# A change to a kernel

A Trainium2 kernel in raw Bass. Each change is traced through the code before it is run; then its result is given, and at the end why.

## The inputs

From the reference program:

~~~python
kernel_name = 'mk_seq_postln_d1_jaxref_r4_68da40'
~~~

The reference program's inputs, by name, type and shape:

~~~text
L0_attn_x: float32 [8, 2048, 256]
L0_attn_q_w: float32 [256, 256]
L0_attn_q_b: float32 [256]
L0_attn_k_w: float32 [256, 256]
L0_attn_k_b: float32 [256]
L0_attn_v_w: float32 [256, 256]
L0_attn_v_b: float32 [256]
L0_attn_conv_w: float32 [256, 1, 3]
L0_attn_conv_b: float32 [256]
L0_attn_out_w: float32 [256, 256]
L0_attn_out_b: float32 [256]
L0_ffn_ln_gamma: float32 [256]
L0_ffn_ln_beta: float32 [256]
L0_ffn_fc1_q: int32 [256, 1024]
L0_ffn_fc1_scales: float32 [2, 1024]
L0_ffn_fc1_bias: float32 [1024]
L0_ffn_fc2_q: int32 [1024, 256]
L0_ffn_fc2_scales: float32 [8, 256]
L0_ffn_fc2_bias: float32 [256]
~~~

## The kernel

This version passes the check below. Parts that the changes do not touch are left out, as marked.

~~~python
from contextlib import ExitStack
import concourse.bass as bass
from concourse import mybir
F32 = mybir.dt.float32
F32R = mybir.dt.float32r
I32 = mybir.dt.int32
ALU = mybir.AluOpType
ACT = mybir.ActivationFunctionType
AX = mybir.AxisListType
P = 128
B, N, C = 8, 2048, 256
H, D = 16, 16
NK = N // 2
F = 1024
QB = 512
NB = B * N // QB
BPB = N // QB
CC = C // P
FC = F // P
TT = QB // P
KB = QB // 2
KT = NK // P
G = 4
HG = H // G
KMAX = 3 * D
VC = 2 * D
STEPS = G * KT
LEAD = 12
EPS = 1e-5
QB_C, KB_C, VB_C, CB_C, GA_C, BE_C, CW_C, B1_C = 0, 2, 4, 6, 8, 10, 12, 18
NCOLS = B1_C + FC
OB_R, B2_R, S1_R, S2_R = 0, C, 2 * C, 2 * C + CC * F
NROWS = S2_R + FC * C
def build_layer(nc, x, wq_t, wk_t, wv_t, wo_t, w1_q, w2_q, cols, rows, out):
    x_blk = x.rearrange("(n t p) c -> n p t c", t=TT, p=P)
    out_blk = out.rearrange("(n t p) c -> n p t c", t=TT, p=P)
    scratch = lambda name, shape: nc.dram_tensor(name, shape, F32, kind="Internal").ap()
    q_hi_d, q_lo_d = scratch("q_hi_d", [NB, C, QB]), scratch("q_lo_d", [NB, C, QB])
    k_hi_d, k_lo_d = scratch("k_hi_d", [B, C, NK]), scratch("k_lo_d", [B, C, NK])
    v_d = scratch("v_d", [B, NK, H * VC])
    o_d = scratch("o_d", [NB, H, VC, QB])
    rden_d = scratch("rden_d", [NB, H, QB])
    with ExitStack() as whole:
        keep = lambda name, shape, dt=F32: whole.enter_context(nc.sbuf_tensor(name, shape, dt))
        col = keep("col", [P, NCOLS])
        ident = keep("ident", [P, P])
        wo = keep("wo", [P, CC, C])
        w1_hi, w1_lo = keep("w1_hi", [P, CC, F], F32R), keep("w1_lo", [P, CC, F], F32R)
        w2_hi, w2_lo = keep("w2_hi", [P, FC, C], F32R), keep("w2_lo", [P, FC, C], F32R)
        b1, b1_half = keep("b1", [P, FC]), keep("b1_half", [P, FC])
        ob = keep("ob", [P, TT, C])
        b2_half = keep("b2_half", [P, TT, C])
        qb_scaled = keep("qb_scaled", [P, CC])
        minus_half = keep("minus_half", [P, TT])
        with ExitStack() as until_finish:
            room = lambda name, shape, dt=F32: until_finish.enter_context(nc.sbuf_tensor(name, shape, dt))
            wq, wk, wv = (room(n, [P, CC, C]) for n in ("wq", "wk", "wv"))
            q_s = [room(f"q_s{g}", [P, HG, QB], F32R) for g in range(G)]
            k_s = [room(f"k_s{g}", [P, 2, NK], F32R) for g in range(G)]
            v_s = [room(f"v_s{g}", [P, KT, HG, VC]) for g in range(G)]
            q_loaded = [until_finish.enter_context(nc.semaphore(f"q_loaded{g}")) for g in range(G)]
            kv_loaded = [until_finish.enter_context(nc.semaphore(f"kv_loaded{g}")) for g in range(G)]
# ... lines 63 to 66 left out
def stage(nc):
    ctx = ExitStack()
    sb = lambda name, shape, dt=F32: ctx.enter_context(nc.sbuf_tensor(name, shape, dt))
    ps = lambda name, shape: ctx.enter_context(nc.psum_tensor(name, shape, F32))
    sem = lambda name: ctx.enter_context(nc.semaphore(name))
    return ctx, sb, ps, sem
def load_q(sp, e, n, g):
    for h in range(2):
        for r, src in enumerate((e["q_hi_d"], e["q_hi_d"], e["q_lo_d"])):
            heads = src[n][g * HG * D:(g + 1) * HG * D, :].rearrange("(a h d) t -> h d a t", h=2, d=D)
            at = h * KMAX + r * D
            sp.dma_start(e["q_s"][g][at:at + D, h::2, :].bitcast(F32), heads[h]).then_inc(e["q_loaded"][g], 16)
def load_kv(sp, e, b, g):
    for h in range(2):
        for r, src in enumerate((e["k_hi_d"], e["k_lo_d"], e["k_hi_d"])):
            heads = src[b][g * HG * D:(g + 1) * HG * D, :].rearrange("(a h d) t -> h d a t", h=2, d=D)
            at = h * KMAX + r * D
            sp.dma_start(e["k_s"][g][at:at + D, :, :].bitcast(F32), heads[h]).then_inc(e["kv_loaded"][g], 16)
    vs = e["v_d"][b].rearrange("(t p) c -> p t c", p=P)[:, :, g * HG * VC:(g + 1) * HG * VC]
    sp.dma_start(e["v_s"][g][:, :, :, :].rearrange("p t h c -> p t (h c)"), vs).then_inc(e["kv_loaded"][g], 16)
def setup(nc, e):
    col, ident, wo, b1, b1_half, ob, b2_half = (e[k] for k in ("col", "ident", "wo", "b1", "b1_half", "ob", "b2_half"))
    qb_scaled, minus_half = e["qb_scaled"], e["minus_half"]
    ctx, sb, ps, sem = stage(nc)
    with ctx:
# ... lines 92 to 99 left out
        small_loaded, w1_loaded, w2_loaded, wo_loaded, wqkv_loaded = (
            sem(n) for n in ("small_loaded", "w1_loaded", "w2_loaded", "wo_loaded", "wqkv_loaded"))
        consts, masked, vb_up, bias_up, filled = (sem(n) for n in ("consts", "masked", "vb_up", "bias_up", "filled"))
        w1_up, w2_up, scaled, full_up, hi_up, b1_done = (
            sem(n) for n in ("w1_up", "w2_up", "w2_scaled", "full_up", "w_hi_up", "b1_done"))
        FH = FC // 2
# ... lines 106 to 109 left out
        def _(sp):
            by_row = lambda a: a.rearrange("(a p) n -> p a n", p=P)
            sp.dma_start(col[:, :], e["cols"]).then_inc(small_loaded, 16)
            sp.dma_start(w1_int[:, :, :], by_row(e["w1_q"])).then_inc(w1_loaded, 16)
            for c in range(CC):
                scales = e["rows"][:, S1_R + c * F:S1_R + (c + 1) * F]
                sp.dma_start(w1_s[:, c, :], scales.to_broadcast([P, F])).then_inc(w1_loaded, 16)
            sp.dma_start(row[:, :], e["rows"][:, 0:S1_R]).then_inc(small_loaded, 16)
            sp.dma_start(w2_int[:, :, :], by_row(e["w2_q"])).then_inc(w2_loaded, 16)
            for k in (0, FH):
                scales = e["rows"][:, S2_R + k * C:S2_R + (k + FH) * C]
                sp.dma_start(w2_s[:, k:k + FH, :].rearrange("p a n -> p (a n)"), scales.to_broadcast([P, FH * C]))\
                    .then_inc(w2_loaded, 16)
            sp.dma_start(wo[:, :, :], by_row(e["wo_t"])).then_inc(wo_loaded, 16)
            for name in ("wq", "wk", "wv"):
                sp.dma_start(e[name][:, :, :], by_row(e[name + "_t"])).then_inc(wqkv_loaded, 16)
            sp.wait_ge(wqkv_loaded, 3 * 16)
        @block.gpsimd
        def _(pool):
            pool.memset(ones[:, :], 1.0).then_inc(consts, 1)
            pool.memset(half[:, :], 0.5).then_inc(consts, 1)
            pool.memset(minus_half[:, :], -0.5).then_inc(consts, 1)
            pool.memset(ident[:, :], 0.0).then_inc(masked, 1)
            pool.wait_ge(masked, 1)
            pool.affine_select(out=ident[:, :], in_=ident[:, :], compare_op=ALU.not_equal, fill=1.0, base=0,
                               pattern=[[-1, P]], channel_multiplier=1).then_inc(masked, 1)
            for i, (full, hi, lo) in enumerate(pieces):
                pool.wait_ge(hi_up, i + 1)
                pool.tensor_tensor(lo, full, hi.bitcast(F32), ALU.subtract)
        @block.scalar
        def _(act):
            act.wait_ge(w2_loaded, 3 * 16)
            for k in (0, FH):
                nc.scalar.activation(w2_s[:, k:k + FH, :], w2_s[:, k:k + FH, :], ACT.Copy, scale=0.25)\
                    .then_inc(scaled, 1)
        @block.tensor
        def _(pe):
            pe.wait_ge(consts, 3)
            pe.wait_ge(small_loaded, 2 * 16)
            pe.matmul(b2_ps[:, :], half[:, :], row[:, B2_R:B2_R + C], start=True, stop=True).then_inc(bias_up, 1)
            pe.wait_ge(w1_up, CC)
            for f in range(FC):
                for c in range(CC):
                    last = pe.matmul(b1_ps[:, f:f + 1], w1_f[:, c, f * P:(f + 1) * P], col[:, BE_C + c:BE_C + c + 1],
                                     start=c == 0, stop=c == CC - 1)
            last.then_inc(b1_done, 1)
            pe.wait_ge(vb_up, CC)
            pe.wait_ge(wo_loaded, 16)
            for c in range(CC):
                pe.matmul(ob_ps[:, :], vb_wide[:, c, :], wo[:, c, :], start=c == 0, stop=False)
            pe.matmul(ob_ps[:, :], ones[0:1, :], row[:, OB_R:OB_R + C], start=False, stop=True).then_inc(bias_up, 1)
        @block.vector
        def _(dve):
            dve.wait_ge(consts, 3)
            dve.wait_ge(small_loaded, 2 * 16)
            for c in range(CC):
                dve.tensor_scalar(vb_wide[:, c, :], ones[:, :], col[:, VB_C + c:VB_C + c + 1], None,
                                  ALU.mult).then_inc(vb_up, 1)
            dve.tensor_scalar(qb_scaled[:, :], col[:, QB_C:QB_C + CC], float(D) ** -0.5, None, ALU.mult)
            dve.wait_ge(w1_loaded, (1 + CC) * 16)
            for c in range(CC):
                dve.scalar_tensor_tensor(out=w1_f[:, c, :], in0=w1_int[:, c, :], scalar=-128.0, in1=w1_s[:, c, :],
                                         op0=ALU.add, op1=ALU.mult).then_inc(w1_up, 1)
            for c in range(CC):
                dve.wait_ge(w1_up, c + 1)
                dve.tensor_scalar(w1_g[:, c, :], w1_f[:, c, :], col[:, GA_C + c:GA_C + c + 1], None,
                                  ALU.mult).then_inc(full_up, 1)
            for c in range(CC):
                dve.wait_ge(full_up, c + 1)
                dve.tensor_copy(pieces[c][1], pieces[c][0]).then_inc(hi_up, 1)
            for i, k in enumerate((0, FH)):
                dve.wait_ge(scaled, i + 1)
                dve.scalar_tensor_tensor(out=w2_f[:, k:k + FH, :], in0=w2_int[:, k:k + FH, :], scalar=-128.0,
                                         in1=w2_s[:, k:k + FH, :], op0=ALU.add, op1=ALU.mult).then_inc(full_up, 1)
            for i in range(CC, CC + 2):
                dve.wait_ge(full_up, i + 1)
                dve.tensor_copy(pieces[i][1], pieces[i][0]).then_inc(hi_up, 1)
            for g in range(G):
                dve.memset(e["k_s"][g][2 * KMAX:P, :, :].bitcast(F32), 1.0)
                dve.memset(e["q_s"][g][:, :, :].bitcast(F32), 0.0)
            dve.wait_ge(bias_up, 2)
            dve.tensor_copy(b2_half[:, :, :], b2_ps[:, :].unsqueeze(1).to_broadcast([P, TT, C]))
            dve.tensor_copy(ob[:, :, :], ob_ps[:, :].unsqueeze(1).to_broadcast([P, TT, C]))
            dve.wait_ge(b1_done, 1)
            dve.tensor_tensor(b1[:, :], b1_ps[:, :], col[:, B1_C:B1_C + FC], ALU.add).then_inc(filled, 1)
            dve.wait_ge(filled, 1)
            dve.tensor_scalar(b1_half[:, :], b1[:, :], 0.5, None, ALU.mult)
def project(nc, e):
    x_blk, col, ident, wq, wk, wv, qb_scaled = (
        e[k] for k in ("x_blk", "col", "ident", "wq", "wk", "wv", "qb_scaled"))
    q_hi_d, q_lo_d, k_hi_d, k_lo_d, v_d = (e[k] for k in ("q_hi_d", "q_lo_d", "k_hi_d", "k_lo_d", "v_d"))
    ctx, sb, ps, sem = stage(nc)
    with ctx:
        two = range(2)
# ... lines 204 to 217 left out
        x_loaded = [sem(f"x_loaded{j}") for j in range(BPB)]
        stored = [sem(f"stored{i}") for i in two]
        turned, xt_up, edge_up, acc_up, conv_up = (sem(n) for n in ("turned", "xt_up", "edge_up", "acc_up", "conv_up"))
        q_mm, k_mm, v_mm = sem("q_mm"), sem("k_mm"), sem("v_mm")
# ... lines 222 to 224 left out
        ST = 5 * 16
# ... lines 226 to 236 left out
        def _(sp):
            def load(b, j):
                sp.dma_start(x_in[j][:, :, :], x_blk[BPB * b + j]).then_inc(x_loaded[j], 16)
            def store(b, j):
                m, i = BPB * b + j, j % 2
                done = 2 * m + 5
                sp.wait_ge(lo_up, done)
                sp.wait_ge(v_up, done)
                sp.wait_ge(begun, 1)
                by_row = lambda a: a.rearrange("(c p) n -> p c n", p=P)
                sp.dma_start(by_row(q_hi_d[m]), q_hi[i][:, :, :].bitcast(F32)).then_inc(stored[i], 16)
                sp.dma_start(by_row(q_lo_d[m]), q_lo[i][:, :, :].bitcast(F32)).then_inc(stored[i], 16)
                keys = slice(j * KB, (j + 1) * KB)
                sp.dma_start(by_row(k_hi_d[b])[:, :, keys], k_hi[i][:, :, :].bitcast(F32)).then_inc(stored[i], 16)
                sp.dma_start(by_row(k_lo_d[b])[:, :, keys], k_lo[i][:, :, :].bitcast(F32)).then_inc(stored[i], 16)
                sp.dma_start(by_row(v_d[b][keys, :]), v_f[i][:, :, :, :].rearrange("p t h c -> p t (h c)"))\
                    .then_inc(stored[i], 16)
            sp.sem_inc(begun, 1)
            for given in (edge_up, conv_up, k_up, *stored):
                sp.sem_inc(given, 1)
            sp.sem_inc(v_mm, 2)
            sp.sem_inc(q_mm, 1 + CC)
            sp.sem_inc(lo_up, 3)
            sp.sem_inc(v_up, 3)
            for j in range(BPB):
                load(0, j)
            with sp.Fori(0, B - 1) as b:
                for j in range(BPB):
                    sp.wait_ge(turned, CC * (BPB * b + j + 1))
                    sp.wait_ge(begun, 1)
                    load(b + 1, j)
                    store(b, j)
            for j in range(BPB):
                if j == 0:
                    for i in two:
                        sp.wait_ge(stored[i], 1 + ST * BPB // 2)
                load_kv(sp, e, 0, j)
                load_q(sp, e, 0, j)
                store(B - 1, j)
            for i in two:
                sp.wait_ge(stored[i], 1 + ST * NB // 2)
        @block.tensor
        def _(pe):
            def turn(b, j):
                m, i = BPB * b + j, j % 2
                pe.wait_ge(x_loaded[j % BPB], 16 * (b + j // BPB + 1))
                for c in range(CC):
                    pe.wait_ge(xt_up, CC * m + c + 1)
                    for t in range(TT):
                        last = pe.transpose(xt_ps[c][:, t * P:(t + 1) * P], x_in[j % BPB][:, t, c * P:(c + 1) * P],
                                            ident[:, :])
                    last.then_inc(turned, 1)
            def products(b, j):
                m, i = BPB * b + j, j % 2
                pe.wait_ge(xt_up, CC * m + 2 * CC)
                for h in range(CC):
                    pe.wait_ge(q_up, CC * m + h + 1)
                    for c in range(CC):
                        last = pe.matmul(q_ps[h][:, :], wq[:, c, h * P:(h + 1) * P], x_t[i][:, c, 1:QB + 1],
                                         start=c == 0, stop=c == CC - 1)
                    last.then_inc(q_mm, 1)
                pe.wait_ge(conv_up, 1 + CC * m + CC)
                pe.wait_ge(k_up, 1 + CC * m)
                for h in range(CC):
                    for c in range(CC):
                        last = pe.matmul(k_ps[:, h, :], wk[:, c, h * P:(h + 1) * P], conv[i][:, c, :],
                                         start=c == 0, stop=c == CC - 1)
                last.then_inc(k_mm, 1)
                pe.wait_ge(v_up, 3 + 2 * m)
                for t in range(KB // P):
                    for c in range(CC):
                        last = pe.matmul(v_ps[:, t, :], conv[i][:, c, t * P:(t + 1) * P], wv[:, c, :],
                                         start=c == 0, stop=c == CC - 1)
                last.then_inc(v_mm, 1)
            turn(0, 0)
            each_block(pe, turn, products)
        @block.scalar
        def _(act):
            def turned_out(b, j):
                m, i = BPB * b + j, j % 2
                act.wait_ge(q_mm, 1 + CC * m)
                act.wait_ge(edge_up, 1 + m)
                for c in range(CC):
                    act.wait_ge(turned, CC * m + c + 1)
                    nc.scalar.activation(x_t[i][:, c, 1:QB + 1], xt_ps[c][:, :], ACT.Copy).then_inc(xt_up, 1)
            def products_out(b, j):
                m, i = BPB * b + j, j % 2
                act.wait_ge(lo_up, 1 + 2 * m)
                for h in range(CC):
                    act.wait_ge(q_mm, 1 + CC * m + h + 1 + CC)
                    nc.scalar.activation(q_f[i][:, h, :], q_ps[h][:, :], ACT.Identity,
                                         bias=qb_scaled[:, h:h + 1], scale=float(D) ** -0.5).then_inc(q_up, 1)
                act.wait_ge(k_mm, m + 1)
                for h in range(CC):
                    nc.scalar.activation(k_f[i][:, h, :], k_ps[:, h, :], ACT.Identity,
                                         bias=col[:, KB_C + h:KB_C + h + 1]).then_inc(k_up, 1)
                act.wait_ge(stored[i], 1 + BPB * ST // 2 * b + ST * (j // 2))
                act.wait_ge(v_mm, 1 + m + 2)
                nc.scalar.activation(v_f[i][:, :, :, 0:D], v_ps[:, :, :].rearrange("p t (h d) -> p t h d", h=H),
                                     ACT.Copy).then_inc(v_up, 2)
            act.sem_inc(xt_up, CC)
            act.sem_inc(q_up, CC)
            act.wait_ge(ones_up, 2)
            turned_out(0, 0)
            each_block(act, turned_out, products_out)
        @block.vector
        def _(dve):
            def convolve(b, j):
                m, i = BPB * b + j, j % 2
                dve.wait_ge(conv_up, 1 + CC * m)
                if j % BPB == 0:
                    dve.memset(x_t[i][:, :, 0:1], 0.0).then_inc(edge_up, 1)
                else:
                    dve.tensor_copy(x_t[i][:, :, 0:1], x_t[1 - i][:, :, QB:QB + 1]).then_inc(edge_up, 1)
                dve.wait_ge(edge_up, 1 + m + 1)
                dve.wait_ge(v_mm, 1 + m)
                dve.wait_ge(xt_up, CC * m + 2 * CC)
                w = lambda c, k: col[:, CW_C + 3 * c + k:CW_C + 3 * c + k + 1]
                for c in range(CC):
                    dve.tensor_scalar(acc[0][:, c, :], x_t[i][:, c, 0:QB:2], w(c, 0), col[:, CB_C + c:CB_C + c + 1],
                                      ALU.mult, ALU.add).then_inc(acc_up, 1)
                for c in range(CC):
                    dve.wait_ge(acc_up, 2 * CC * m + c + 1)
                    dve.scalar_tensor_tensor(out=acc[1][:, c, :], in0=x_t[i][:, c, 1:QB:2], scalar=w(c, 1),
                                             in1=acc[0][:, c, :], op0=ALU.mult, op1=ALU.add).then_inc(acc_up, 1)
                for c in range(CC):
                    dve.wait_ge(acc_up, 2 * CC * m + CC + c + 1)
                    dve.scalar_tensor_tensor(out=conv[i][:, c, :], in0=x_t[i][:, c, 2:QB + 1:2], scalar=w(c, 2),
                                             in1=acc[1][:, c, :], op0=ALU.mult, op1=ALU.add).then_inc(conv_up, 1)
            def upper_halves(b, j):
                m, i = BPB * b + j, j % 2
                dve.wait_ge(stored[i], 1 + BPB * ST // 2 * b + ST * (j // 2))
                dve.wait_ge(q_up, CC * m + 2 * CC)
                dve.tensor_copy(q_hi[i][:, :, :], q_f[i][:, :, :]).then_inc(hi_up, 1)
                dve.wait_ge(k_up, 1 + CC * m + CC)
                dve.tensor_copy(k_hi[i][:, :, :], k_f[i][:, :, :]).then_inc(hi_up, 1)
            convolve(0, 0)
            each_block(dve, convolve, upper_halves)
        @block.gpsimd
        def _(pool):
            for i in two:
                pool.memset(v_f[i][:, :, :, :], 1.0).then_inc(ones_up, 1)
            with pool.Fori(0, B) as b:
                for j in range(BPB):
                    m, i = BPB * b + j, j % 2
                    pool.wait_ge(stored[i], 1 + BPB * ST // 2 * b + ST * (j // 2))
                    pool.wait_ge(hi_up, 2 * m + 1)
                    pool.tensor_tensor(q_lo[i][:, :, :], q_f[i][:, :, :], q_hi[i][:, :, :].bitcast(F32),
                                       ALU.subtract).then_inc(lo_up, 1)
                    pool.wait_ge(hi_up, 2 * m + 2)
                    pool.tensor_tensor(k_lo[i][:, :, :], k_f[i][:, :, :], k_hi[i][:, :, :].bitcast(F32),
                                       ALU.subtract).then_inc(lo_up, 1)
def attention(nc, e):
    o_d, ident, q_s, k_s, v_s, q_loaded, kv_loaded = (
        e[k] for k in ("o_d", "ident", "q_s", "k_s", "v_s", "q_loaded", "kv_loaded"))
    ctx, sb, ps, sem = stage(nc)
    with ctx:
        two, groups = range(2), range(G)
        RING = 3
        probs = [sb(f"probs{i}", [P, HG, QB]) for i in two]
        half_max = [sb(f"half_max{i}", [P, TT * HG, 2]) for i in two]
        neg_max = [sb(f"neg_max{i}", [P, TT * HG]) for i in two]
        max_row = [sb(f"max_row{i}", [TT * HG, P], F32R) for i in two]
        o_sb = [sb(f"o_sb{i}", [P, QB]) for i in two]
        score_ps = [ps(f"score_ps{i}", [P, 2, QB]) for i in two]
        spare_ps = [ps(f"spare_ps{i}", [P, QB]) for i in range(RING)]
        pv_ps = ps("pv_ps", [P, QB])
        m_loaded = [sem(f"m_loaded{g}") for g in groups]
        o_stored = [sem(f"o_stored{i}") for i in two]
        first_mm, first_used, maxed, turned, row_up = (
            sem(n) for n in ("first_mm", "first_used", "maxed", "max_turned", "row_up"))
        scored, exped, pv_done, o_up = (sem(n) for n in ("scored", "exped", "pv_done", "o_up"))
        begun = sem("sp_begun2")
        QL, KVL, ML, OS = 6 * 16, 7 * 16, 16, 16
        half_rows = range(2)
        TURN = (2 * KT - LEAD) % KT
        def bank(s, u):
            return spare_ps[(4 * s + u + (s - TURN - 1 + KT) // KT) % RING]
        assert (4 * STEPS + G) % RING == 0
        block = ctx.enter_context(nc.Block())
        @block.sync
        def _(sp):
            def load_max(n, g):
                sp.wait_ge(row_up, 1 + G * n + g + 1)
                sp.wait_ge(begun, 1)
                last_rows = q_s[g][P - 1:P, :, :].rearrange("p h (t q) -> p (h t) q", t=TT)
                sp.dma_start(last_rows.bitcast(F32), max_row[g % 2][:, :].bitcast(F32))\
                    .then_inc(m_loaded[g], 16)
            def one_block(n, refill, next_kv):
                for g in groups:
                    if g + 1 < G:
                        load_max(n, g + 1)
                    elif refill:
                        load_max(n + 1, 0)
                    if refill:
                        if next_kv is None:
                            sp.wait_ge(scored, 2 * (STEPS * n + KT * (g + 1)))
                        else:
                            sp.wait_ge(pv_done, STEPS * n + KT * (g + 1) + 2)
                            sp.wait_ge(begun, 1)
                            load_kv(sp, e, next_kv, g)
                            sp.wait_ge(kv_loaded[g], KVL * (next_kv + 1))
                        sp.wait_ge(begun, 1)
                        load_q(sp, e, n + 1, g)
                    sp.wait_ge(o_up, 1 + G * n + g + 1)
                    sp.wait_ge(begun, 1)
                    heads = o_d[n][g * HG:(g + 1) * HG, :, :].rearrange("h c t -> (h c) t")
                    sp.dma_start(heads, o_sb[g % 2][:, :]).then_inc(o_stored[g % 2], 16)
            sp.sem_inc(begun, 1)
            for given in (*o_stored, *m_loaded, o_up, row_up):
                sp.sem_inc(given, 1)
            load_max(0, 0)
            with sp.Fori(0, B - 1) as b:
                for j in range(BPB):
                    one_block(BPB * b + j, True, b + 1 if j == BPB - 1 else None)
            for j in range(BPB):
                one_block(BPB * (B - 1) + j, j < BPB - 1, None)
            for i in two:
                sp.wait_ge(o_stored[i], 1 + OS * NB * G // 2)
        @block.tensor
        def _(pe):
            def first(n, part, u):
                g, r = part // KT % G, part % KT
                n1 = n + part // STEPS
                if r == 0 and u == 0:
                    pe.wait_ge(q_loaded[g], QL * (n1 + 1))
                    if isinstance(n1, int) and n1 == 0:
                        pe.wait_ge(kv_loaded[g], KVL)
                t, a, h, keys = r // 2, r % 2, u % 2, u // 2
                s = part - LEAD
                if s % KT == TURN + 1 and u == RING - 1 and s > TURN - KT:
                    pe.wait_ge(row_up, 1 + G * n + (s - TURN - 1 + KT) // KT + 1)
                else:
                    near = s % KT == TURN + 1 and u < RING - 1
                    pe.wait_ge(first_used, 4 * (STEPS * n + part) + u + 1 + near)
                pe.matmul(bank(s, u)[:, :], q_s[g][0:P - 1, 2 * a + h, t * P:(t + 1) * P],
                          k_s[g][0:P - 1, a, keys * 512:(keys + 1) * 512], start=True, stop=True)\
                    .then_inc(first_mm, 1)
            def turn_max(n, s, more):
                g = (s - TURN) // KT + 1
                pe.wait_ge(maxed, G * n + g + 1)
                pe.wait_ge(first_used, 4 * STEPS * n + (4 * (s + LEAD) + 2 if more else 4 * STEPS) + RING)
                pe.transpose(bank(s, 4)[0:TT * HG, 0:P], neg_max[g % 2][:, :], ident[:, :]).then_inc(turned, 1)
            def scores(n, s, a):
                n, s = (n + 1, 0) if s == STEPS else (n, s)
# ... lines 482 to 485 left out
                for h in half_rows:
                    last = pe.matmul(score_ps[a][:, h, :], k_s[g][:, a, t * P:(t + 1) * P],
                                     q_s[g][:, 2 * a + h, :], start=True, stop=True)
                last.then_inc(scored, 1)
            def weigh(n, s):
# ... lines 491 to 494 left out
                for h in range(HG):
                    last = pe.matmul(pv_ps[h * VC:(h + 1) * VC, :], v_s[g][:, t, h, :], probs[s % 2][:, h, :],
                                     start=t == 0, stop=t == KT - 1)
                last.then_inc(pv_done, 1)
            def one_block(n, more):
                for s in range(STEPS):
                    ahead = more or s + LEAD < STEPS
                    follow = more or s + 1 < STEPS
                    if ahead:
                        first(n, s + LEAD, 0)
                    if follow:
                        scores(n, s + 1, 0)
                    if ahead:
                        first(n, s + LEAD, 1)
                    if follow:
                        scores(n, s + 1, 1)
                    if ahead:
                        first(n, s + LEAD, 2)
                    weigh(n, s)
                    if ahead:
                        first(n, s + LEAD, 3)
                    if s % KT == TURN and (more or s + KT < STEPS):
                        turn_max(n, s, more or s + LEAD < STEPS)
            pe.sem_inc(first_used, RING)
            pe.sem_inc(exped, 2)
            for part in range(LEAD):
                for u in range(4):
                    first(0, part, u)
                if part - LEAD == TURN - KT:
                    turn_max(0, part - LEAD, True)
            scores(0, 0, 0)
            scores(0, 0, 1)
            with pe.Fori(0, NB - 1) as n:
                one_block(n, True)
            one_block(NB - 1, False)
        @block.scalar
        def _(act):
            def exps(n, s):
                n, s = (n + 1, 0) if s == STEPS else (n, s)
                k = STEPS * n + s
                for a in range(2):
                    if a == 0:
                        act.wait_ge(pv_done, k + 1)
                    act.wait_ge(scored, 2 * k + a + 1)
                    nc.scalar.activation(probs[s % 2][:, 2 * a:2 * a + 2, :], score_ps[a][:, :, :], ACT.Exp)\
                        .then_inc(exped, 1)
            def one_block(n, more):
                for s in range(STEPS):
                    if more or s + 1 < STEPS:
                        exps(n, s + 1)
                    if s % KT == KT - 1:
                        g = s // KT
                        act.wait_ge(o_stored[g % 2], 1 + OS * 2 * n + OS * (g // 2))
                        act.wait_ge(pv_done, STEPS * n + s + 1 + 2)
                        nc.scalar.activation(o_sb[g % 2][:, :], pv_ps[:, :], ACT.Copy).then_inc(o_up, 1)
            act.sem_inc(pv_done, 2)
            exps(0, 0)
            with act.Fori(0, NB - 1) as n:
                one_block(n, True)
            one_block(NB - 1, False)
        @block.vector
        def _(dve):
            def maxima(n, part):
                g, r = part // KT % G, part % KT
                t, a = r // 2, r % 2
                for u in range(4):
                    h, keys = u % 2, u // 2
                    i = 4 * (STEPS * n + part) + u
                    dve.wait_ge(first_mm, i + 1)
                    c = (2 * a + h) * TT + t
                    dve.reduce_max(half_max[g % 2][:, c, keys:keys + 1], bank(part - LEAD, u)[:, :], AX.X)\
                        .then_inc(first_used, 1)
                if r == KT - 1:
                    dve.wait_ge(first_used, 4 * (STEPS * n + part + 1) + RING)
                    dve.tensor_reduce(neg_max[g % 2][:, :], half_max[g % 2][:, :, :], AX.X, ALU.max, negate=True)\
                        .then_inc(maxed, 1)
            def rows(n, s):
                g = (s - TURN) // KT + 1
                n, g = (n + 1, 0) if g == G else (n, g)
                slot, full = (g - 2, n + 1) if g >= 2 else (g + 2, n)
                dve.wait_ge(m_loaded[slot], 1 + ML * full)
                dve.wait_ge(turned, G * n + g + 1)
                dve.tensor_copy(max_row[g % 2][:, :], bank(s, 4)[0:TT * HG, 0:P]).then_inc(row_up, 1)
            def one_block(n, more):
                for s in range(STEPS):
                    if more or s + LEAD < STEPS:
                        maxima(n, s + LEAD)
                    if s % KT == TURN and (more or s + KT < STEPS):
                        rows(n, s)
            for part in range(LEAD):
                maxima(0, part)
                if part - LEAD == TURN - KT:
                    rows(0, part - LEAD)
            with dve.Fori(0, NB - 1) as n:
                one_block(n, True)
            one_block(NB - 1, False)
def finish(nc, e):
    x_blk, out_blk, o_d, rden_d, ident, wo = (e[k] for k in ("x_blk", "out_blk", "o_d", "rden_d", "ident", "wo"))
    w1_hi, w1_lo, w2_hi, w2_lo, b1, b1_half, ob, b2_half, minus_half = (
        e[k] for k in ("w1_hi", "w1_lo", "w2_hi", "w2_lo", "b1", "b1_half", "ob", "b2_half", "minus_half"))
    ctx, sb, ps, sem = stage(nc)
    with ctx:
        two = range(2)
        RING = 4
        UNROLL = 4
        x_in = [sb(f"x_res{i}", [P, TT, C]) for i in two]
        num = [sb(f"num{i}", [P, CC, QB]) for i in two]
        rden = [sb(f"rden{i}", [P, CC, QB]) for i in two]
        r1, x1, hid, r3 = (sb(name, [P, TT, C]) for name in ("r1", "x1", "hid", "r3"))
        x1_b2 = [sb(f"x1_b2_{i}", [P, TT, C]) for i in range(UNROLL)]
        h_hi, h_lo = sb("h_hi", [P, CC, QB], F32R), sb("h_lo", [P, CC, QB], F32R)
        tanh, y = [sb(f"tanh{i}", [P, QB]) for i in two], [sb(f"y{i}", [P, QB]) for i in two]
        act_f = [sb(f"act_f{i}", [P, QB]) for i in range(RING)]
        a_hi = [sb(f"a_hi{i}", [P, FC, QB], F32R) for i in two]
        a_lo = [sb(f"a_lo{i}", [P, FC, QB], F32R) for i in two]
        y_out = [sb(f"y_out{i}", [P, TT, C]) for i in two]
        DEN = NB * H // P
        half_of = lambda tiles, k: tiles[k // 2][:, (k % 2) * TT // 2:(k % 2 + 1) * TT // 2, :].rearrange("p t c -> p (t c)")
        dens, rdens = [half_of(x1_b2[2:4], k) for k in range(DEN)], [half_of(y_out, k) for k in range(DEN)]
        stats = [sb(f"stats{i}", [P, TT, 6]) for i in range(3)]
        mv = [sb(f"mv{i}", [P, TT, 2]) for i in range(3)]
        var_e = [sb(f"var_e{i}", [P, TT]) for i in range(3)]
        rstd = [sb(f"rstd{i}", [P, TT]) for i in range(3)]
        proj_ps = [ps(f"proj_ps{i}", [P, 2, C]) for i in two]
        ht_ps = [ps(f"ht_ps{c}", [P, QB]) for c in range(CC)]
        fc1_ps = [ps(f"fc1_ps{i}", [P, QB]) for i in two]
        fc2_ps = [ps(f"fc2_ps{i}", [P, 2, C]) for i in two]
        den_loaded = [sem(f"den_loaded{k}") for k in range(DEN)]
        rden_stored = [sem(f"rden_stored{k}") for k in range(DEN)]
        in_loaded = [sem(f"in_loaded{i}") for i in two]
        out_stored = [sem(f"out_stored{i}") for i in two]
        rden_up, attn_up, xob_up, proj_mm, r1_up = (sem(n) for n in ("rden_up", "attn_up", "xob_up", "proj_mm", "r1_up"))
        st = [sem(f"st{i}") for i in range(3)]
        pw = [sem(f"pw{i}") for i in range(3)]
        x1_up, x1b_up, hid_up, ht_mm, hhi_up, hlo_up = (
            sem(n) for n in ("x1_up", "x1b_up", "hid_up", "ht_mm", "hhi_up", "hlo_up"))
        fc1_mm, pre_up, act_up, ahi_up, alo_up, fc2_mm, r3_up, y_up = (
            sem(n) for n in ("fc1_mm", "pre_up", "act_up", "ahi_up", "alo_up", "fc2_mm", "r3_up", "y_up"))
        sp_begun = sem("sp_begun3")
        LD = (1 + 2 * CC) * 16
        SN = 2 * TT + 1
        FIRST, LAST = -2, NB + 1
        TURNS = (NB - 4) // UNROLL
        block = ctx.enter_context(nc.Block())
        class Round:
            def __init__(self, i, k):
                self.i, self.k, self.n = i, k, UNROLL * i + 2 + k
            def has(self, d):
                return not isinstance(self.i, int) or 0 <= self.n + d < NB
            def buf(self, d, count=2):
                return (2 + self.k + d) % count
            def pair(self, d):
                return 2 * self.i + (2 + self.k + d) // 2
        def rounds(eng, body):
            for n in range(FIRST, 2):
                body(Round(0, n - 2))
            with eng.Fori(0, TURNS) as i:
                for k in range(UNROLL):
                    body(Round(i, k))
            for n in range(2 + UNROLL * TURNS, LAST + 1):
                body(Round(TURNS, n - 2 - UNROLL * TURNS))
        @block.sync
        def _(sp):
            def load(n, j):
                sp.dma_start(x_in[j][:, :, :], x_blk[n]).then_inc(in_loaded[j], 16)
                for c in range(CC):
                    heads = slice(c * P // D, (c + 1) * P // D)
                    sp.dma_start(num[j][:, c, :], o_d[n][heads, 0:D, :]).then_inc(in_loaded[j], 16)
                    each_row = rden_d[n][heads, :].unsqueeze(1).to_broadcast([P // D, D, QB])
                    sp.dma_start(rden[j][:, c, :], each_row).then_inc(in_loaded[j], 16)
            def body(r):
                n = r.n
                if r.has(0) and r.has(2):
                    sp.wait_ge(r1_up, 2 * n + 3)
                    sp.wait_ge(sp_begun, 1)
                    load(n + 2, r.buf(2))
                if r.has(-2):
                    sp.wait_ge(y_up, 1 + TT * n - TT)
                    sp.wait_ge(sp_begun, 1)
                    sp.dma_start(out_blk[n - 2], y_out[r.buf(-2)][:, :, :]).then_inc(out_stored[r.buf(-2)], 16)
            sp.sem_inc(sp_begun, 1)
            for given in (fc1_mm, ht_mm, *out_stored, hlo_up, r1_up, r3_up, x1b_up, y_up):
                sp.sem_inc(given, 1)
            sp.sem_inc(fc2_mm, 3)
            all_dens = o_d.rearrange("n h c t -> (n h) c t")[:, D, :]
            all_rdens = rden_d.rearrange("n h t -> (n h) t")
            for k in range(DEN):
                sp.dma_start(dens[k], all_dens[k * P:(k + 1) * P, :]).then_inc(den_loaded[k], 16)
            for k in range(DEN):
                sp.wait_ge(rden_up, k + 1)
                sp.dma_start(all_rdens[k * P:(k + 1) * P, :], rdens[k]).then_inc(rden_stored[k], 16)
                if k == 0:
                    sp.wait_ge(rden_stored[0], 16)
                    for j in two:
                        load(j, j)
            for k in range(1, DEN):
                sp.wait_ge(rden_stored[k], 16)
            rounds(sp, body)
            for j in two:
                sp.wait_ge(out_stored[j], 1 + 16 * NB // 2)
        @block.tensor
        def _(pe):
            def project_out(n, j):
                pe.wait_ge(attn_up, n + 1)
                pe.wait_ge(r1_up, 1 + 2 * n)
                for t in range(TT):
                    for c in range(CC):
                        last = pe.matmul(proj_ps[t // 2][:, t % 2, :], num[j][:, c, t * P:(t + 1) * P], wo[:, c, :],
                                         start=c == 0, stop=c == CC - 1)
                    if t % 2:
                        last.then_inc(proj_mm, 1)
            def turn_hidden(n):
                pe.wait_ge(hid_up, TT * n + TT)
                pe.wait_ge(hlo_up, 1 + CC * n)
                for c in range(CC):
                    for t in range(TT):
                        last = pe.transpose(ht_ps[c][:, t * P:(t + 1) * P], hid[:, t, c * P:(c + 1) * P], ident[:, :])
                    last.then_inc(ht_mm, 1)
            def fc1(n, f):
# ... lines 714 to 748 left out
        def _(act):
            def hidden_hi(n):
                act.wait_ge(fc1_mm, 1 + FC * n)
                for c in range(CC):
                    act.wait_ge(ht_mm, 1 + CC * n + c + 1)
                    nc.scalar.activation(h_hi[:, c, :], ht_ps[c][:, :], ACT.Copy).then_inc(hhi_up, 1)
            def body(r):
                n = r.n
                if r.has(0):
                    for f in range(FC):
                        act.wait_ge(act_up, FC * n + f + 1)
                        act.wait_ge(fc1_mm, 1 + FC * n + f + 1)
                        nc.scalar.activation(tanh[f % 2][:, :], fc1_ps[f % 2][:, :], ACT.Tanh,
                                             bias=b1_half[:, f:f + 1], scale=0.5).then_inc(pre_up, 1)
                        nc.scalar.activation(y[f % 2][:, :], fc1_ps[f % 2][:, :], ACT.Identity,
                                             bias=b1[:, f:f + 1]).then_inc(pre_up, 1)
                if r.has(1):
                    hidden_hi(n + 1)
            act.sem_inc(pre_up, 4)
            act.sem_inc(act_up, 2)
            rounds(act, body)
        @block.vector
        def _(dve):
            def statistics(n, k, src):
                for t in range(TT):
                    dve.bn_stats(stats[k][:, t, :], src[:, t, :]).then_inc(st[k], 1)
                dve.drain()
                for t in range(TT):
                    dve.bn_aggr(mv[k][:, t, :], stats[k][:, t, :]).then_inc(st[k], 1)
                dve.wait_ge(st[k], SN * n + 2 * TT)
                dve.tensor_scalar(var_e[k][:, :], mv[k][:, :, 1], EPS, None, ALU.add).then_inc(st[k], 1)
            def normalise(n, k, src, dst, up):
                dve.wait_ge(pw[k], n + 1)
                for t in range(TT):
                    dve.tensor_scalar(dst[:, t, :], src[:, t, :], mv[k][:, t, 0:1], rstd[k][:, t:t + 1],
                                      ALU.subtract, ALU.mult).then_inc(up, 1)
            def residual_1(n, j):
                dve.wait_ge(xob_up, n + 1)
                for a in two:
                    dve.wait_ge(proj_mm, 2 * n + a + 1)
                    dve.tensor_tensor(r1[:, 2 * a:2 * a + 2, :], proj_ps[a][:, :, :], x_in[j][:, 2 * a:2 * a + 2, :],
                                      ALU.add).then_inc(r1_up, 1)
            def residual_3(n, slot):
                dve.wait_ge(x1b_up, 1 + n + 1)
                dve.wait_ge(y_up, 1 + TT * n)
                for a in two:
                    dve.wait_ge(fc2_mm, 2 * n + a + 1 + 3)
                    dve.tensor_tensor(r3[:, 2 * a:2 * a + 2, :], fc2_ps[a][:, :, :],
                                      x1_b2[slot][:, 2 * a:2 * a + 2, :], ALU.add).then_inc(r3_up, 1)
            def hidden_lo(n):
                for c in range(CC):
                    dve.wait_ge(hhi_up, CC * n + c + 1)
                    dve.tensor_tensor(h_lo[:, c, :], ht_ps[c][:, :], h_hi[:, c, :].bitcast(F32), ALU.subtract)\
                        .then_inc(hlo_up, 1)
# ... lines 803 to 811 left out
            def body(r):
                n = r.n
                tile = (lambda f: activate(n, r.buf(0), f)) if r.has(0) else (lambda f: None)
                if r.has(-2):
                    residual_3(n - 2, r.buf(-2, UNROLL))
# ... lines 817 to 834 left out
                    dve.wait_ge(ht_mm, 1 + CC * n + CC)
                    normalise(n + 1, 1, x1, hid, hid_up)
                tile(4)
                if r.has(-2):
                    dve.wait_ge(out_stored[r.buf(-2)], 1 + 16 * r.pair(-2))
                    normalise(n - 2, 2, r3, y_out[r.buf(-2)], y_up)
                tile(5)
                tile(6)
                if r.has(1):
                    hidden_lo(n + 1)
                tile(7)
            dve.sem_inc(alo_up, RING)
            for k in range(DEN):
                dve.wait_ge(den_loaded[k], 16)
                dve.reciprocal(rdens[k], dens[k]).then_inc(rden_up, 1)
            rounds(dve, body)
        @block.gpsimd
        def _(pool):
            def root(n, k):
                pool.wait_ge(st[k], SN * (n + 1))
                pool.tensor_tensor(rstd[k][:, :], var_e[k][:, :], minus_half[:, :], ALU.pow).then_inc(pw[k], 1)
            def lower(n, j, f):
                pool.wait_ge(ahi_up, FC * n + f + 1)
                pool.tensor_tensor(a_lo[j][:, f, :], act_f[f % RING][:, :], a_hi[j][:, f, :].bitcast(F32), ALU.subtract)\
                    .then_inc(alo_up, 1)
            def body(r):
                n = r.n
                tile = (lambda f: lower(n, r.buf(0), f)) if r.has(0) else (lambda f: None)
                tile(0)
                if r.has(-2):
                    root(n - 2, 2)
                if r.has(1):
                    root(n + 1, 0)
                tile(1)
                tile(2)
                if r.has(1):
                    root(n + 1, 1)
                tile(3)
                if r.has(2):
                    j = r.buf(2)
                    pool.wait_ge(in_loaded[j], LD * (r.pair(2) + 1))
                    pool.tensor_tensor(num[j][:, :, :], num[j][:, :, :], rden[j][:, :, :], ALU.mult).then_inc(attn_up, 1)
                tile(4)
                if r.has(2):
                    pool.tensor_tensor(x_in[j][:, :, :], x_in[j][:, :, :], ob[:, :, :], ALU.add).then_inc(xob_up, 1)
                tile(5)
                if r.has(1):
                    pool.wait_ge(x1_up, TT * n + 2 * TT)
                    pool.tensor_tensor(x1_b2[r.buf(1, UNROLL)][:, :, :], x1[:, :, :], b2_half[:, :, :], ALU.add)\
                        .then_inc(x1b_up, 1)
                tile(6)
                tile(7)
            rounds(pool, body)
def kernel(L0_attn_x, L0_attn_q_w, L0_attn_q_b, L0_attn_k_w, L0_attn_k_b, L0_attn_v_w, L0_attn_v_b, L0_attn_conv_w,
           L0_attn_conv_b, L0_attn_out_w, L0_attn_out_b, L0_ffn_ln_gamma, L0_ffn_ln_beta, L0_ffn_fc1_q,
# ... lines 890 to 893 left out
    def by_channel(v):
        return np.asarray(v).reshape(-1, P).T
# ... lines 896 to 908 left out
    arrays = {k: np.ascontiguousarray(v) for k, v in arrays.items()}
    nc = bacc.Bacc("TRN2", target_bir_lowering=False, num_devices=1)
    args = {k: nc.dram_tensor(k + "_in", v.shape, mybir.dt.from_np(v.dtype), kind="ExternalInput").ap()
            for k, v in arrays.items()}
    out = nc.dram_tensor("y_out_d", (B * N, C), F32, kind="ExternalOutput").ap()
# ... lines 914 to 917 left out
~~~

## The check

Each version is built for the chip and then run in the instruction-level simulator with its race detector on. The run must end, and the outputs must be finite and agree with the reference within bounds. A version can fail by a data race, a semaphore race, a deadlock, NaN or inf, wrong values, a read of memory that it has not written, or a refusal by the build. The simulator fills memory that was never written with NaN and refuses most reads of bytes that still belong to an earlier tile.

## Change 1, to the kernel above

~~~diff
--- before.py
+++ after.py
@@ -24,6 +24,7 @@
 HG = H // G
 KMAX = 3 * D
 VC = 2 * D
+DEN = NB * H // P
 STEPS = G * KT
 LEAD = 12
 EPS = 1e-5
@@ -40,6 +41,8 @@
     v_d = scratch("v_d", [B, NK, H * VC])
     o_d = scratch("o_d", [NB, H, VC, QB])
     rden_d = scratch("rden_d", [NB, H, QB])
+    all_dens = o_d.rearrange("n h c t -> (n h) c t")[:, D, :].rearrange("(k p) t -> k p t", p=P)
+    all_rdens = rden_d.rearrange("n h t -> (n h) t").rearrange("(k p) t -> k p t", p=P)
     with ExitStack() as whole:
         keep = lambda name, shape, dt=F32: whole.enter_context(nc.sbuf_tensor(name, shape, dt))
         col = keep("col", [P, NCOLS])
@@ -133,6 +136,12 @@
             pool.wait_ge(masked, 1)
             pool.affine_select(out=ident[:, :], in_=ident[:, :], compare_op=ALU.not_equal, fill=1.0, base=0,
                                pattern=[[-1, P]], channel_multiplier=1).then_inc(masked, 1)
+            pool.wait_ge(masked, 2)
+            for g in range(G):
+                pool.memset(e["k_s"][g][2 * KMAX:P, :, :].bitcast(F32), 1.0).then_inc(masked, 1)
+            pool.wait_ge(masked, 2 + G)
+            for g in range(G):
+                pool.memset(e["q_s"][g][:, :, :].bitcast(F32), 0.0)
             for i, (full, hi, lo) in enumerate(pieces):
                 pool.wait_ge(hi_up, i + 1)
                 pool.tensor_tensor(lo, full, hi.bitcast(F32), ALU.subtract)
@@ -184,9 +193,6 @@
             for i in range(CC, CC + 2):
                 dve.wait_ge(full_up, i + 1)
                 dve.tensor_copy(pieces[i][1], pieces[i][0]).then_inc(hi_up, 1)
-            for g in range(G):
-                dve.memset(e["k_s"][g][2 * KMAX:P, :, :].bitcast(F32), 1.0)
-                dve.memset(e["q_s"][g][:, :, :].bitcast(F32), 0.0)
             dve.wait_ge(bias_up, 2)
             dve.tensor_copy(b2_half[:, :, :], b2_ps[:, :].unsqueeze(1).to_broadcast([P, TT, C]))
             dve.tensor_copy(ob[:, :, :], ob_ps[:, :].unsqueeze(1).to_broadcast([P, TT, C]))
@@ -266,12 +272,11 @@
                     sp.wait_ge(begun, 1)
                     load(b + 1, j)
                     store(b, j)
+            for i in two:
+                sp.wait_ge(stored[i], 1 + ST * BPB // 2)
+            load_kv(sp, e, 0, 0)
+            load_q(sp, e, 0, 0)
             for j in range(BPB):
-                if j == 0:
-                    for i in two:
-                        sp.wait_ge(stored[i], 1 + ST * BPB // 2)
-                load_kv(sp, e, 0, j)
-                load_q(sp, e, 0, j)
                 store(B - 1, j)
             for i in two:
                 sp.wait_ge(stored[i], 1 + ST * NB // 2)
@@ -387,8 +392,8 @@
                     pool.tensor_tensor(k_lo[i][:, :, :], k_f[i][:, :, :], k_hi[i][:, :, :].bitcast(F32),
                                        ALU.subtract).then_inc(lo_up, 1)
 def attention(nc, e):
-    o_d, ident, q_s, k_s, v_s, q_loaded, kv_loaded = (
-        e[k] for k in ("o_d", "ident", "q_s", "k_s", "v_s", "q_loaded", "kv_loaded"))
+    o_d, all_dens, all_rdens, ident, q_s, k_s, v_s, q_loaded, kv_loaded = (
+        e[k] for k in ("o_d", "all_dens", "all_rdens", "ident", "q_s", "k_s", "v_s", "q_loaded", "kv_loaded"))
     ctx, sb, ps, sem = stage(nc)
     with ctx:
         two, groups = range(2), range(G)
@@ -398,6 +403,7 @@
         neg_max = [sb(f"neg_max{i}", [P, TT * HG]) for i in two]
         max_row = [sb(f"max_row{i}", [TT * HG, P], F32R) for i in two]
         o_sb = [sb(f"o_sb{i}", [P, QB]) for i in two]
+        dens, rdens = [sb(f"dens{k}", [P, QB]) for k in range(DEN - 1)], [sb(f"rdens{k}", [P, QB]) for k in range(DEN - 1)]
         score_ps = [ps(f"score_ps{i}", [P, 2, QB]) for i in two]
         spare_ps = [ps(f"spare_ps{i}", [P, QB]) for i in range(RING)]
         pv_ps = ps("pv_ps", [P, QB])
@@ -406,6 +412,7 @@
         first_mm, first_used, maxed, turned, row_up = (
             sem(n) for n in ("first_mm", "first_used", "maxed", "max_turned", "row_up"))
         scored, exped, pv_done, o_up = (sem(n) for n in ("scored", "exped", "pv_done", "o_up"))
+        den_loaded, rden_up, rden_stored = sem("early_den_loaded"), sem("early_rden_up"), sem("early_rden_stored")
         begun = sem("sp_begun2")
         QL, KVL, ML, OS = 6 * 16, 7 * 16, 16, 16
         half_rows = range(2)
@@ -445,12 +452,24 @@
             sp.sem_inc(begun, 1)
             for given in (*o_stored, *m_loaded, o_up, row_up):
                 sp.sem_inc(given, 1)
+            for g in groups[1:]:
+                load_kv(sp, e, 0, g)
+                load_q(sp, e, 0, g)
             load_max(0, 0)
             with sp.Fori(0, B - 1) as b:
                 for j in range(BPB):
                     one_block(BPB * b + j, True, b + 1 if j == BPB - 1 else None)
-            for j in range(BPB):
-                one_block(BPB * (B - 1) + j, j < BPB - 1, None)
+            for j in range(BPB - 1):
+                one_block(BPB * (B - 1) + j, True, None)
+            for i in two:
+                sp.wait_ge(o_stored[i], 1 + OS * (DEN - 1) * P // H * G // 2)
+            for k in range(DEN - 1):
+                sp.dma_start(dens[k][:, :], all_dens[k]).then_inc(den_loaded, 16)
+            one_block(NB - 1, False, None)
+            sp.wait_ge(rden_up, DEN - 1)
+            for k in range(DEN - 1):
+                sp.dma_start(all_rdens[k], rdens[k][:, :]).then_inc(rden_stored, 16)
+            sp.wait_ge(rden_stored, 16 * (DEN - 1))
             for i in two:
                 sp.wait_ge(o_stored[i], 1 + OS * NB * G // 2)
         @block.tensor
@@ -588,8 +607,12 @@
             with dve.Fori(0, NB - 1) as n:
                 one_block(n, True)
             one_block(NB - 1, False)
+            dve.wait_ge(den_loaded, 16 * (DEN - 1))
+            for k in range(DEN - 1):
+                dve.reciprocal(rdens[k][:, :], dens[k][:, :]).then_inc(rden_up, 1)
 def finish(nc, e):
-    x_blk, out_blk, o_d, rden_d, ident, wo = (e[k] for k in ("x_blk", "out_blk", "o_d", "rden_d", "ident", "wo"))
+    x_blk, out_blk, o_d, rden_d, all_dens, all_rdens, ident, wo = (
+        e[k] for k in ("x_blk", "out_blk", "o_d", "rden_d", "all_dens", "all_rdens", "ident", "wo"))
     w1_hi, w1_lo, w2_hi, w2_lo, b1, b1_half, ob, b2_half, minus_half = (
         e[k] for k in ("w1_hi", "w1_lo", "w2_hi", "w2_lo", "b1", "b1_half", "ob", "b2_half", "minus_half"))
     ctx, sb, ps, sem = stage(nc)
@@ -608,9 +631,7 @@
         a_hi = [sb(f"a_hi{i}", [P, FC, QB], F32R) for i in two]
         a_lo = [sb(f"a_lo{i}", [P, FC, QB], F32R) for i in two]
         y_out = [sb(f"y_out{i}", [P, TT, C]) for i in two]
-        DEN = NB * H // P
-        half_of = lambda tiles, k: tiles[k // 2][:, (k % 2) * TT // 2:(k % 2 + 1) * TT // 2, :].rearrange("p t c -> p (t c)")
-        dens, rdens = [half_of(x1_b2[2:4], k) for k in range(DEN)], [half_of(y_out, k) for k in range(DEN)]
+        dens, rdens = sb("last_dens", [P, QB]), sb("last_rdens", [P, QB])
         stats = [sb(f"stats{i}", [P, TT, 6]) for i in range(3)]
         mv = [sb(f"mv{i}", [P, TT, 2]) for i in range(3)]
         var_e = [sb(f"var_e{i}", [P, TT]) for i in range(3)]
@@ -619,8 +640,7 @@
         ht_ps = [ps(f"ht_ps{c}", [P, QB]) for c in range(CC)]
         fc1_ps = [ps(f"fc1_ps{i}", [P, QB]) for i in two]
         fc2_ps = [ps(f"fc2_ps{i}", [P, 2, C]) for i in two]
-        den_loaded = [sem(f"den_loaded{k}") for k in range(DEN)]
-        rden_stored = [sem(f"rden_stored{k}") for k in range(DEN)]
+        den_loaded, rden_stored = sem("den_loaded"), sem("rden_stored")
         in_loaded = [sem(f"in_loaded{i}") for i in two]
         out_stored = [sem(f"out_stored{i}") for i in two]
         rden_up, attn_up, xob_up, proj_mm, r1_up = (sem(n) for n in ("rden_up", "attn_up", "xob_up", "proj_mm", "r1_up"))
@@ -676,19 +696,12 @@
             for given in (fc1_mm, ht_mm, *out_stored, hlo_up, r1_up, r3_up, x1b_up, y_up):
                 sp.sem_inc(given, 1)
             sp.sem_inc(fc2_mm, 3)
-            all_dens = o_d.rearrange("n h c t -> (n h) c t")[:, D, :]
-            all_rdens = rden_d.rearrange("n h t -> (n h) t")
-            for k in range(DEN):
-                sp.dma_start(dens[k], all_dens[k * P:(k + 1) * P, :]).then_inc(den_loaded[k], 16)
-            for k in range(DEN):
-                sp.wait_ge(rden_up, k + 1)
-                sp.dma_start(all_rdens[k * P:(k + 1) * P, :], rdens[k]).then_inc(rden_stored[k], 16)
-                if k == 0:
-                    sp.wait_ge(rden_stored[0], 16)
-                    for j in two:
-                        load(j, j)
-            for k in range(1, DEN):
-                sp.wait_ge(rden_stored[k], 16)
+            for j in two:
+                load(j, j)
+            sp.dma_start(dens[:, :], all_dens[DEN - 1]).then_inc(den_loaded, 16)
+            sp.wait_ge(rden_up, 1)
+            sp.dma_start(all_rdens[DEN - 1], rdens[:, :]).then_inc(rden_stored, 16)
+            sp.wait_ge(rden_stored, 16)
             rounds(sp, body)
             for j in two:
                 sp.wait_ge(out_stored[j], 1 + 16 * NB // 2)
@@ -844,9 +857,8 @@
                     hidden_lo(n + 1)
                 tile(7)
             dve.sem_inc(alo_up, RING)
-            for k in range(DEN):
-                dve.wait_ge(den_loaded[k], 16)
-                dve.reciprocal(rdens[k], dens[k]).then_inc(rden_up, 1)
+            dve.wait_ge(den_loaded, 16)
+            dve.reciprocal(rdens[:, :], dens[:, :]).then_inc(rden_up, 1)
             rounds(dve, body)
         @block.gpsimd
         def _(pool):
~~~

### Trace

1. The diff, hunk by hunk.
   - Module: `DEN = NB * H // P`.
   - `build_layer`: `all_dens`, `all_rdens`, DRAM views of `o_d`, `rden_d`.
   - `setup`: the `k_s` and `q_s` memsets move from vector to gpsimd; `masked` gains G counts.
   - `project`: only group 0 is loaded ahead of the last stores.
   - `attention`: `dens`, `rdens` (three pairs), three semaphores, loads of groups 1 to 3 at the start of sync, three early reciprocals.
   - `finish`: two own tiles replace the aliases in `x1_b2` and `y_out`; one reciprocal remains; `load(j, j)` moves first.

2. Shapes. NB = 8·2048/512 = 32, so DEN = 32·16/128 = 4. `o_d` is [32,16,32,512]; merging n and h gives [512,32,512], `[:, D, :]` gives [512,512] with one row stride, and the split gives [4,128,512]. View k covers n = 8k to 8k+7. `all_rdens` is [4,128,512] as well. Both reach the stages as `e[k]`. How `e` is filled lies in the left-out lines of `build_layer`.

3. Setup, gpsimd. `masked` goes to 1 (memset) and 2 (`affine_select`). `wait_ge(masked, 2)` passes, four `k_s` memsets take it to 6, and `wait_ge(masked, 2 + G)` is 6. Every increment comes from gpsimd ahead of the wait on the same queue, so it cannot block. Both memsets write SBUF as fp32; partitions 96 to 127 are legal for this engine. The tiles are not PSUM.

4. Does the delay of `pool.wait_ge(hi_up, i + 1)` hold anyone? The vector engine waits for `consts`, incremented before the new lines, and for nothing gpsimd does after them. The q memsets carry no increment, yet `load_q` first writes `q_s` in `project`, a later block. The `lo` subtractions in the same queue likewise carry no increment and are read only in `finish`; the block boundary is what orders both. Who else writes row 127 of `q_s`? `load_max`, in a still later block.

5. Project, sync. `stored[i]` gets 80 per store and two stores per slot per batch: `1 + ST * BPB // 2` = 161. That is the same wait, placed before the same first load. At that point batches 0 to 6 have been issued, and slot reuse by scalar, vector and gpsimd waited for earlier counts, so batch 0 is in DRAM. `load_kv(0, 0)` and `load_q(0, 0)` read batch 0; `store(B - 1, j)` writes batch 7. The regions are disjoint. The final wait, 1 + 80·16 = 1281 per slot, is unchanged.

6. Attention start. Sync issues the loads of groups 1, 2, 3 with no wait, then `load_max(0, 0)`, which waits for `row_up` of 2. Tensor runs parts 0 to 11 first: parts 0 to 7 use group 0 and parts 8 to 11 group 1. Part 8 waits for `q_loaded[1]` ≥ 96 and `kv_loaded[1]` ≥ 112. Those DMAs are ahead of `load_max` in sync order, so no cycle forms.

7. Groups 2 and 3 are the difficult place. Part 16 (s = 4) is inside `Fori`, where n is not an int, so `pe.wait_ge(kv_loaded[g], KVL)` is not emitted. Of the two load waits in `first`, only `pe.wait_ge(q_loaded[g], QL * (n1 + 1))`, 96, stands before the read of `k_s[2]`. Can the keys be missing when the queries are complete? Earlier, project's last `stored` wait followed those loads; now no such block end lies between.

8. Continuing with the DMA order. `load_kv` for group 2 is issued before `load_q` for group 2 on the same queue. The Trainium skill's DMA page states that completion is not FIFO, but that each engine's semaphore increment is a strongly ordered write that lands after every earlier write from that SDMA engine. It also gives k as the largest divisor up to 16 of the slowest dims. The key pieces have 16 partitions (k = 16), `v_s` has 128 (k = 16), and the query pieces have 16 (k = 16). So 96 on `q_loaded[2]` includes sixteen increments from each query DMA, each behind all key and value writes of its engine. The k = 1 trap of that page does not arise. On hardware the order holds. The old form also had no printed `kv_loaded` wait for groups 2 and 3 in `first`, and leaned on the same property through `stored`. Whether the detector grants it is the remaining doubt; lines of `scores` and `weigh` are left out. `weigh` reads `v_s[2]` later still.

9. The early denominators. Sync waits for `o_stored[i]` ≥ 1 + 16·3·128//16·4//2 = 769. Blocks 0 to 23 contribute 2·16 per slot: 768 plus the initial 1. By then sync has issued up to block 30, and scalar waited for `o_stored` before each reuse of `o_sb`, so one store at most per slot is in flight; a count of 769 cannot be formed from later partial increments. Loads k = 0, 1, 2 read n = 0 to 23. Block 31 writes n = 31 and a store in flight belongs to block 30, so no overlap exists.

10. Tail handshake. Three loads take `den_loaded` to 48. Vector, after its last block, waits for 48 and increments `rden_up` to 3. Sync meanwhile runs `one_block(31, False, None)`, whose `load_max` and `o_up` needs come from vector and scalar work that precedes the new vector lines. It then waits for 3, stores, and waits for 48. Each semaphore gets one total and one wait, so there is neither a cycle nor an ambiguous count. `one_block(..., True, None)` for j = 0 to 2 equals the old `j < BPB - 1`.

11. Space. Attention holds about 43,700 bytes of kept tiles, 88,064 of q/k/v and weights, and 34,176 of its own: about 166,000. Finish: 43,700 kept plus 160,224 gives about 203,900 against about 212,800. Both fit, the second with about 9 KB spare.

12. Finish. `load(0,0)` and `load(1,1)` read `rden_d` of n = 0 and 1, from k = 0, stored in attention and awaited by `wait_ge(rden_stored, 48)`. View 3 (n = 24 to 31) is loaded after attention's closing `o_stored` wait, inverted, stored, and awaited at 16 before `rounds`, whose loads go from n = 2. Vector's reciprocal waits for `den_loaded` 16. Dropping the aliases removes conflicts with `x1_b2` and `y_out` and takes away no wait that others used.

13. Weighing. No cycle, miscount, unwritten read or overflow was found. The riskiest access is the read of `k_s[2]` and `k_s[3]` in block 0; `pe.wait_ge(q_loaded[g], QL * (n1 + 1))` closes it through the strongly ordered increments on all 16 engines. The forecast is a pass; should it fail, a race there comes first.

Verdict before the run: it passes the check (chance of passing: 70 in 100).

### Result

The version passed the check.

## Why change 1 passed

A near version failed with a data race:

~~~text
RaceCondition: Serialization hazard (Pool instruction with Q7 core 6 writing SBUF partitions 96-111 then Pool instruction with Q7 core 0 writing SBUF partitions 96-111): the earlier instruction is Pool instruction #10 and engine Pool is only synchronized with Pool instructions through #8 when the current instruction issues; two Q7 cores both reading, or both writing, the same 16 SBUF partitions at the same time can corrupt data and hang the Pool engine (seen on trn2 hardware). Make the Pool engine wait for the earlier instruction's completion before it issues the current one.
Earlier instruction:
[cut]
~~~

From that version to this one:

~~~diff
--- before.py
+++ after.py
@@ -137,4 +137,5 @@
             pool.affine_select(out=ident[:, :], in_=ident[:, :], compare_op=ALU.not_equal, fill=1.0, base=0,
                                pattern=[[-1, P]], channel_multiplier=1).then_inc(masked, 1)
+            pool.wait_ge(masked, 2)
             for g in range(G):
                 pool.memset(e["k_s"][g][2 * KMAX:P, :, :].bitcast(F32), 1.0).then_inc(masked, 1)
~~~

The place most likely to break is where gpsimd work changes its start partition. `affine_select` writes `ident` from partition 0, so core 6 holds 96-111. The `k_s` memsets start at `2 * KMAX` = 96. Cores count from the operand's start, so core 0 holds 96-111.

The added `pool.wait_ge(masked, 2)` makes `affine_select` finish first, since its own completion raises `masked` from 1 to 2. The near version lacks only that line, and its message names the hazard: core 6 writing 96-111, then core 0. The earlier instruction is cut from the message, so the pair is likely `affine_select` followed by the first `k_s` memset.

The way back has the same shape: core 0 holds 96-111 in the `k_s` memsets, and core 6 holds them in the `q_s` memsets from partition 0. `pool.wait_ge(masked, 2 + G)` = 6 covers all four. Removing that line is not run.

The rule on two cores writing one 16-partition block is the message's; the GPSIMD page of the Trainium skill supports it, as consecutive Pool instructions are no barrier between cores. In the kernel before the change, the vector engine did these memsets, so no such pair of Pool memsets existed.

On a chip. No chip run of this version is shown, and a pass in the simulator leaves that open.

The trace in hindsight. The forecast was right, but it never reached the hazard that the near version shows. Step 3 recounts `masked` correctly (1, 2, 6) and asks only whether the waits block. It does not ask why they stand between instructions of one queue, nor compare start partitions 0 and 96. Step 13 therefore ranks the `k_s[2]` read first.

161, 1281, 769 and the space sums (43,712 kept, 160,224 in `finish`) recount correctly.

Step 8's doubt, whether the detector accepts the order of `load_kv` before `load_q`, is settled for the simulator by the pass. Step 2 rested on left-out lines of `build_layer`, and step 8 partly on those of `scores` and `weigh`.

To carry over. When memsets move to gpsimd, compare the start partitions of neighbouring Pool instructions. Where the starts differ and the partitions overlap, look for a wait on the earlier one's completion, in both directions.
